# A change to a kernel

A Trainium2 kernel in raw Bass. Each change is traced through the code before it is run; then its result is given, and at the end why.

## The inputs

From the reference program:

~~~python
kernel_name = 'mk_audio_tower_d1_tok_audfeat4096_r4_644864'
~~~

The reference program's inputs, by name, type and shape:

~~~text
x: float32 [16, 64, 2048]
L0_tok_conv_in_w: float32 [128, 64, 7]
L0_tok_dw_w: float32 [128, 1, 5]
L0_tok_dw_b: float32 [128]
L0_tok_pw_w: float32 [128, 128, 1]
L0_tok_gn1_w: float32 [128]
L0_tok_gn1_b: float32 [128]
L0_tok_gn2_w: float32 [128]
L0_tok_gn2_b: float32 [128]
L0_attn_w_qa: float32 [1024, 384]
L0_attn_g_qa: float32 [384]
L0_attn_w_qb: float32 [384, 6144]
L0_attn_w_kva: float32 [1024, 192]
L0_attn_g_kva: float32 [128]
L0_attn_w_kvb: float32 [128, 8192]
L0_attn_w_o: float32 [4096, 1024]
L0_ffn_W_base: float32 [1024, 1024]
L0_ffn_b_base: float32 [1024]
L0_ffn_W_router: float32 [8, 1024]
L0_ffn_A: float32 [8, 16, 1024]
L0_ffn_B: float32 [8, 1024, 16]
~~~

## The kernel

This version passes the check below. Parts that the changes do not touch are left out, as marked.

~~~python
from contextlib import ExitStack
import concourse.bass as bass
from concourse import mybir
F32 = mybir.dt.float32
F16 = mybir.dt.float16
I32 = mybir.dt.int32
ALU = mybir.AluOpType
ACT = mybir.ActivationFunctionType
AX = mybir.AxisListType
B, CI, T, CH = 16, 64, 2048, 128
TAPS, PAD, DW_TAPS, DW_PAD = 7, 3, 5, 2
XW = T + 2 * PAD
PAIRS = (TAPS + 1) // 2
D = T // 2
P = 128
KT = D // P
QR, KVR, RD, NH = 384, 128, 64, 32
QT = QR // P
QK = RD + 128
TOK = B * CH
CHUNK = 512
HEADS = 4
GROUPS = NH // HEADS
QUAD = 4
QUADS = B // QUAD
ROUNDS = GROUPS * QUADS
RAW_Q, RAW_K, RAW_V, RAW_O, RAW_R = 0, QR, QR + P, QR + 2 * P, QR + 2 * P + D
# ... lines 28 to 37 left out
QC_S, KC_S = 2.0**6, 2.0**6
KR_S, QRO_S = 2.0**7, 2.0**7
WP_S, WR_S, M_S = 2.0**9, 2.0**8, 2.0**10
QP_S = QC_S * WP_S / 2.0**7
PR_S = 2.0**12
O_S = 2.0**8
# ... lines 44 to 60 left out
def wait_apart(eng, passed, *waits):
    for sem, value in waits:
        eng.wait_ge(sem, value)
    eng.sem_inc(passed, 1)
class Chain:
    def __init__(self, eng, sem, batch, per, passed=None):
        self.eng, self.sem, self.base, self.per, self.n = eng, sem, batch * per, per, 0
        self.passed = passed
    def __call__(self, ins, apart=True):
        self.n += 1
        assert self.n <= self.per
        ins.then_inc(self.sem, 1)
        if self.n < self.per and apart:
            if self.passed:
                wait_apart(self.eng, self.passed, (self.sem, self.base + self.n))
            else:
                self.eng.wait_ge(self.sem, self.base + self.n)
# ... lines 78 to 83 left out
def token_phase(nc, keep, raw_loaded, x_d, wc_d, wqk_d, pw_d, rows_d, params_d, consts_d, heads_d):
    AHEAD, MID, HID, PROJ, TAIL = -2, 1, 2, 3, 4
    LAST = B - 1
    with ExitStack() as ctx:
        def sb(name, shape, dt=F32):
            return ctx.enter_context(nc.sbuf_tensor(name, shape, dt))
        def pb(name):
            return ctx.enter_context(nc.psum_tensor(name, [P, CHUNK], F32))
        def sem(name):
            return ctx.enter_context(nc.semaphore(name))
        x_f = keep["wide0"]
        x_h = [keep["wide1"][:, :].bitcast(F16)[:, i * XW:(i + 1) * XW] for i in range(2)]
        x_l = [sb(f"x_l{i}", [P, XW], F16) for i in range(2)]
# ... lines 97 to 99 left out
        dw_h, dw_l = sb("dw_h", [P, D], F16), sb("dw_l", [P, D], F16)
        hid = sb("hid", [P, D])
        ht_h, ht_l = sb("ht_h", [P, D], F16), sb("ht_l", [P, D], F16)
        q_g, k_g, k_n = sb("q_g", [P, QR]), sb("k_g", [P, KVR]), sb("k_n", [P, KVR])
        diag = sb("diag", [P, P])
        kr_a, kr_b, kr2 = sb("kr_a", [P, RD]), sb("kr_b", [P, RD]), sb("kr2", [P, 2 * RD])
# ... lines 106 to 112 left out
        junk = sb("junk", [P, QR], F16)
        ss, rv, ry, rt, nrm, rinv = (sb(n, [P, 2]) for n in ("ss", "rv", "ry", "rt", "nrm", "rinv"))
        conv_ps = [pb("conv_ps0"), pb("conv_ps1")]
        stat_ps, turn_ps = pb("stat_ps"), pb("turn_ps")
        pw_ps = [pb("pw_ps0"), pb("pw_ps1")]
        q_ps, kv_ps = pb("q_ps"), pb("kv_ps")
        raw = {n: keep["resid"][:, (B - 6) * D + at:(B - 6) * D + at + width] for n, at, width in (
# ... lines 120 to 126 stand in the diff
         st1_ready, st2_ready, stat_done, s_copied, gn_step, gelu1_done, dw_step, dw_hi, dw_lo, pw_done,
         bn2_done, gelu2_done, bn3_step, ln_step, hid_done, ht_done, ht_hi, ht_lo, proj_done, ss_done,
         rms_step, rinv_done, q_taken, diag_done, kn_done, kr_step, tail1_done, tail2_done, t1_hi, t1_lo,
         kc_hi, kc_lo, t2_hi, t2_lo) = (sem(n) for n in (
             "pool_passed dve_passed zeroed zeroed_x x_loaded x_hi x_lo conv_done y1_copied bn1_done "
             "st1_ready st2_ready stat_done s_copied gn_step gelu1_done dw_step dw_hi dw_lo pw_done "
# ... lines 133 to 137 left out
        params, gains, resid = keep["params"], keep["gains"], keep["resid"]
        ident = keep["consts"][:, 0:P]
        cos, sin = keep["consts"][:, P:P + RD], keep["consts"][:, P + RD:P + 2 * RD]
# ... lines 141 to 148 left out
        def need(eng, sem, value, most):
            if isinstance(value, int):
# ... lines 151 to 153 left out
            eng.wait_ge(sem, value)
        @block.sync
        def _(sp):
            def load(b):
                sp.dma_start(x_f[0:CI, PAD:PAD + T], x_d[bass.ds(b, 1), :, :].rearrange("a c t -> (a c) t")
                             ).then_inc(x_loaded, 16)
                sp.dma_start(x_f[CI:P, PAD - 1:PAD - 1 + T],
                             x_d[bass.ds(b, 1), :, :].rearrange("a c t -> (a c) t")).then_inc(x_loaded, 16)
            sp.dma_start(raw["wc"], wc_d).then_inc(w_loaded["wc"], 16)
            sp.wait_ge(zeroed_x, 2)
            load(0)
            sp.dma_start(keep["params"][:, :], params_d).then_inc(w_loaded["params"], 16)
            sp.dma_start(raw["pw"], pw_d).then_inc(w_loaded["pw"], 16)
            sp.dma_start(raw["wqk"], wqk_d).then_inc(w_loaded["wqk"], 16)
            sp.dma_start(keep["consts"][:, :], consts_d).then_inc(w_loaded["consts"], 16)
            sp.dma_start(keep["gains"][:, :], rows_d.partition_broadcast(P)).then_inc(w_loaded["gains"], 16)
            with sp.Fori(1, B) as b:
                sp.wait_ge(x_hi, b)
                sp.wait_ge(x_lo, b)
                load(b)
            sp.wait_ge(x_hi, B)
            sp.wait_ge(x_lo, B)
            sp.dma_start(keep["wide0"][:, 0:RAW], heads_d[0, :, :]).then_inc(raw_loaded[0], 16)
            sp.wait_ge(conv_done, 4 * B)
            sp.dma_start(keep["wide1"][:, 0:RAW], heads_d[1, :, :]).then_inc(raw_loaded[1], 16)
        @block.scalar
        def _(act):
            scales = {"wc": CW_S, "pw": PW_S, "wqk": AW_S}
            def weights_high(n, at=slice(None)):
                act.wait_ge(w_loaded[n], 16)
                act.activation(keep[f"{n}_h"][:, at], raw[n][:, at], ACT.Copy, scale=scales[n]
                               ).then_inc(w_hi[n], 1)
            def x_high(b, p):
                act.wait_ge(x_loaded, b * 32 + 32)
                need(act, conv_done, b * 4 - 4, 4 * B)
                act.activation(x_h[p][:, :], x_f[:, :], ACT.Copy).then_inc(x_hi, 1)
            def copy_y1(i, p, c):
# ... lines 191 to 193 left out
                act.activation(y1[p][:, c * CHUNK:(c + 1) * CHUNK], conv_ps[c % 2][:, :], ACT.Copy
                               ).then_inc(y1_copied, 1)
                if isinstance(i, int) and i == 1:
                    weights_high("wqk", QUARTERS[c])
            def hidden_high(b, hf):
                act.wait_ge(ht_done, b * 2 + (hf + 1))
                if hf == 0:
                    need(act, proj_done, b, B)
                act.activation(ht_h[:, hf * CHUNK:(hf + 1) * CHUNK], turn_ps[:, :], ACT.Copy,
                               scale=LN_S).then_inc(ht_hi, 1)
# ... lines 204 to 212 stand in the diff
                    x_high(1, 1)
                if ok(PROJ):
                    hidden_high(i - PROJ, 0)
                if ok(0):
                    copy_y1(i, p, 1)
                if ok(PROJ):
# ... lines 219 to 226 left out
                if ok(HID):
                    b = i - HID
                    act.wait_ge(gn_step, i * GN_STEPS)
                    for hf in range(2):
                        act.activation(resid[:, bass.ds(b * D + hf * CHUNK, CHUNK)], pw_ps[hf][:, :],
                                       ACT.Gelu, bias=c12[:, 3:4], scale=c12[:, 2:3]).then_inc(gelu2_done, 1)
                if ok(TAIL):
                    b = i - TAIL
                    act.wait_ge(kn_done, b + 1)
                    act.activation(keep["kc_h"][:, bass.ds(b * P, P)], k_n[:, :], ACT.Copy, scale=KC_S
# ... lines 237 to 239 left out
                if ok(TAIL):
                    b = i - TAIL
                    act.wait_ge(tail1_done, b + 1)
                    act.activation(keep["qct_h"][:, :, bass.ds(b * P, P)],
                                   turn_ps[:, 0:QR].rearrange("p (k n) -> p k n", k=QT),
                                   ACT.Copy, scale=QC_S).then_inc(t1_hi, 1)
                    act.activation(keep["kct_h"][:, bass.ds(b * P, P)], turn_ps[:, QR:QR + P],
                                   ACT.Copy, scale=KC_S).then_inc(t1_hi, 1)
                if ok(MID):
# ... lines 249 to 251 left out
                    act.activation(dw_h[:, :], dw[:, :], ACT.Copy, scale=DW_S).then_inc(dw_hi, 1)
# ... lines 253 to 279 left out
        def _(pool):
# ... lines 281 to 284 left out
            pool.memset(keep["mean_mat"][:, :], 1.0 / P).then_inc(zeroed, 1)
# ... lines 286 to 288 left out
            def group_norms(i):
                waits = [(s_copied, i)]
                if not isinstance(i, int) or i >= 2:
                    waits.append((gelu1_done, i - MID if not isinstance(i, int) else min(i - MID, B)))
                if not isinstance(i, int) or i >= 3:
                    waits.append((gelu2_done, i * 2 - 2 * HID))
                wait_apart(pool, pool_passed, *waits)
# ... lines 296 to 306 left out
            def latent_scales(b):
                waits = [(ss_done, b * 2 + 2)]
                if not isinstance(b, int) or b >= 1:
                    waits.append((rinv_done, b))
                wait_apart(pool, pool_passed, *waits)
# ... lines 312 to 318 left out
            def layer_norm(b):
                waits = [(bn3_step, b * 3 + 3)]
                if not isinstance(b, int) or b >= 1:
                    waits.append((hid_done, b))
                wait_apart(pool, pool_passed, *waits)
# ... lines 324 to 341 left out
            pool.wait_ge(w_loaded["params"], 16)
            pipeline(pool, body, AHEAD, lags, TAIL)
        @block.vector
        def _(dve):
            dve.memset(x_f[:, 0:PAD], 0.0).then_inc(zeroed_x, 1)
            dve.memset(x_f[:, PAD - 1 + T:], 0.0).then_inc(zeroed_x, 1)
            def low(out, src, scale, high, done):
                dve.scalar_tensor_tensor(out=out, in0=src, scalar=scale, in1=high, op0=ALU.mult,
                                         op1=ALU.subtract).then_inc(done, 1)
# ... lines 351 to 353 left out
            def stats1(i, p, c):
                dve.wait_ge(y1_copied, i * 4 + (c + 1))
                dve.bn_stats(bn1[:, c, :], y1[p][:, c * CHUNK:(c + 1) * CHUNK]).then_inc(bn1_done, 1)
# ... lines 357 to 363 left out
            def tap(b, k):
                if k == 0:
                    dve.wait_ge(gelu1_done, b + 1)
                    need(dve, dw_lo, b, B)
                    dve.tensor_scalar(dw[:, :], g1[:, 0:2 * D:2], params[:, 0:1], params[:, 5:6],
                                      ALU.mult, ALU.add).then_inc(dw_step, 1)
                else:
                    dve.wait_ge(dw_step, b * DW_TAPS + k)
                    dve.scalar_tensor_tensor(out=dw[:, :], in0=g1[:, k:k + 2 * D - 1:2],
                                             scalar=params[:, k:k + 1], in1=dw[:, :],
                                             op0=ALU.mult, op1=ALU.add).then_inc(dw_step, 1)
# ... lines 375 to 378 left out
            def take_latents(b):
# ... lines 380 to 387 left out
                dve.tensor_tensor(kr_a[:, :], kv_ps[:, KVR:KVR + RD], cos, ALU.mult).then_inc(kr_step, 1)
# ... lines 389 to 398 left out
            def latent_norms(b):
# ... lines 400 to 406 left out
                dve.tensor_scalar(diag[:, :], ident, rinv[:, 0:1], None, ALU.mult).then_inc(diag_done, 1)
                dve.tensor_scalar(k_n[:, :], k_g[:, :], rinv[:, 1:2], None, ALU.mult).then_inc(kn_done, 1)
            def body(i, p, ok):
# ... lines 410 to 414 left out
                if isinstance(i, int) and i == 2:
                    for n in ("consts", "gains"):
                        dve.wait_ge(w_loaded[n], 16)
# ... lines 418 to 449 left out
                if ok(HID):
# ... lines 451 to 455 left out
                    waits = [(bn3_step, b * 3 + 2)]
                    if not isinstance(b, int) or b >= 1:
                        waits.append((ln_step, b * LN_STEPS))
                    wait_apart(dve, dve_passed, *waits)
# ... lines 460 to 463 left out
                if ok(0):
                    stats1(i, p, 3)
                    waits = [(bn1_done, i * 4 + 4)]
                    if not isinstance(i, int) or i >= 1:
                        waits.append((stat_done, i))
                    wait_apart(dve, dve_passed, *waits)
# ... lines 470 to 493 left out
            dve.wait_ge(w_loaded["params"], 16)
            pipeline(dve, body, -1, lags, TAIL)
        @block.tensor
        def _(pe):
# ... lines 498 to 543 left out
            def body(i, p, ok):
# ... lines 545 to 547 left out
                if isinstance(i, int) and i == 3:
                    pe.wait_ge(w_lo["wqk"], 4)
                    pe.wait_ge(w_loaded["consts"], 16)
# ... lines 551 to 570 left out
                if ok(TAIL):
# ... lines 572 to 578 left out
                    pe.transpose(turn_ps[:, QR:QR + P], k_n[:, :], ident).then_inc(tail1_done, 1)
                if ok(PROJ):
                    project(i - PROJ, 1)
                if ok(TAIL):
# ... lines 583 to 585 left out
                    pe.transpose(turn_ps[:, 0:P], kr2[:, :], ident).then_inc(tail2_done, 1)
# ... lines 587 to 596 left out
class Round:
    def __init__(self, eng, t, parity=None):
        self.eng, self.t, self.known, self.kept = eng, t, isinstance(t, int), {}
        self.parity = t % 2 if self.known else parity
    def held(self, name, value, most):
        if name not in self.kept:
            self.kept[name] = fresh(self.eng, value, most)
        return self.kept[name]
    @property
    def slot(self):
        return self.held("slot", self.t * QUAD, ROUNDS * QUAD)
    @property
    def group(self):
        return self.held("group", self.t // QUADS, GROUPS)
    @property
    def side(self):
        return self.held("side", (self.t // QUADS) % 2, 1)
    @property
    def tok(self):
        return self.held("tok", (self.t % QUADS) * (QUAD * P), TOK - QUAD * P)
    @property
    def half(self):
        if self.parity is not None:
            return self.parity * (HEADS * CHUNK)
        return self.held("half", (self.t % 2) * (HEADS * CHUNK), HEADS * CHUNK)
    @property
    def place(self):
        return self.held("place", self.t % HEADS, HEADS - 1)
def attention_phase(nc, keep, raw_loaded, heads_d):
    with ExitStack() as ctx:
        def sb(name, shape, dt=F32):
            return ctx.enter_context(nc.sbuf_tensor(name, shape, dt))
        def pb(name, dt=F32):
            return ctx.enter_context(nc.psum_tensor(name, [P, CHUNK], dt))
        def sem(name):
            return ctx.enter_context(nc.semaphore(name))
        raws = [keep["wide0"], keep["wide1"]]
        wp_h, wp_l = sb("wp_h", [P, 2, QT, HEADS, P], F16), sb("wp_l", [P, 2, QT, HEADS, P], F16)
# ... lines 635 to 657 stand in the diff
        EXP_SCALE = QK ** -0.5 / (QP_S * KC_S)
        block = ctx.enter_context(nc.Block())
        def rounds(eng, start, body):
            def run(t, more, parity=None):
                def at(k):
                    if isinstance(t, int) and not 0 <= t + k < ROUNDS:
                        return None
                    return Round(eng, t + k if k else t, parity if k == 0 or parity is None else 1 - parity)
                body(at(-1), at(0), at(1), more)
            start()
            run(0, True)
            with eng.Fori(1, ROUNDS - HEADS - 2, 2) as t:
                run(t, True, 1)
                run(t + 1, True, 0)
            run(ROUNDS - HEADS - 1, True)
            with eng.Fori(ROUNDS - HEADS, ROUNDS - 1) as t:
                run(t, False)
# ... lines 675 to 686 stand in the diff
                act.activation(out, src, ACT.Copy, scale=scale).then_inc(done, 1)
            def prod_high(h, p, sd, k, part, bank, fresh):
                act.wait_ge(prod_done, h * 3 + part + 1)
                if part == 0:
                    high(wp_h[:, bass.ds(sd, 1), :, bass.ds(k, 1), :].rearrange("p a t k n -> p (a t) (k n)"),
                         bank[:, 0:QR].rearrange("p (t n) -> p t n", t=QT), WP_S, prod_hi)
                    if not fresh:
                        act.wait_ge(rope_done, h * 4 - 15)
                    high(wr_h[:, bass.ds(sd, 1), :, bass.ds(k * RD, RD)].rearrange("p a t n -> p (a t) n"),
                         raws[p][:, RAW_R:RAW].rearrange("p (t n) -> p t n", t=QT), WR_S, wr_hi)
                else:
                    if not fresh:
                        act.wait_ge(out_done, h * 8 - 31)
                    high(m_h[:, bass.ds((sd * HEADS + k) * D + (part - 1) * CHUNK, CHUNK)], bank[:, :],
                         M_S, prod_hi)
            def query_high(r, j, bank=qp_ps):
                act.wait_ge(qp_done, r.slot + (j + 1))
                if not r.known or r.t >= 2:
                    act.wait_ge(s_done, r.slot - 4)
                high(qp_h[:, bass.ds(r.half + j * CHUNK, CHUNK)], bank[:, :],
                     QP_S / (QC_S * WP_S), qp_hi)
            def rope_high(s):
# ... lines 709 to 715 stand in the diff
            def start():
                for h in range(HEADS):
                    for part in range(3):
                        prod_high(h, h % 2, 0, h, part, start_banks[(3 * h + part) % 4], True)
# ... lines 720 to 727 stand in the diff
                    act.wait_ge(wr_lo, now.t + HEADS)
                    load(now.t + HEADS + 1, 1 - now.parity)
                for j in range(QUAD):
# ... lines 731 to 755 stand in the diff
            def low(out, src, scale, high, done):
                dve.scalar_tensor_tensor(out=out, in0=src, scalar=scale, in1=high, op0=ALU.mult,
                                         op1=ALU.subtract).then_inc(done, 1)
            def prod_low(h, p, sd, k, part, bank):
                dve.wait_ge(prod_hi, h * 3 + part + 1)
                if part == 0:
                    at = (slice(None), bass.ds(sd, 1), slice(None), bass.ds(k, 1), slice(None))
                    low(wp_l[at].rearrange("p a t k n -> p (a t) (k n)"),
                        bank[:, 0:QR].rearrange("p (t n) -> p t n", t=QT), WP_S,
                        wp_h[at].rearrange("p a t k n -> p (a t) (k n)"), prod_lo)
                    dve.wait_ge(wr_hi, h + 1)
                    at = (slice(None), bass.ds(sd, 1), slice(None), bass.ds(k * RD, RD))
                    low(wr_l[at].rearrange("p a t n -> p (a t) n"),
                        raws[p][:, RAW_R:RAW].rearrange("p (t n) -> p t n", t=QT), WR_S,
                        wr_h[at].rearrange("p a t n -> p (a t) n"), wr_lo)
                else:
                    at = bass.ds((sd * HEADS + k) * D + (part - 1) * CHUNK, CHUNK)
                    low(m_l[:, at], bank[:, :], M_S, m_h[:, at], prod_lo)
            def query_low(r, j, bank=qp_ps):
                dve.wait_ge(qp_hi, r.slot + (j + 1))
                at = bass.ds(r.half + j * CHUNK, CHUNK)
                low(qp_l[:, at], bank[:, :], QP_S / (QC_S * WP_S), qp_h[:, at], qp_lo)
# ... lines 778 to 783 stand in the diff
                dve.tensor_tensor(rb[:, :, 0:HR], x[:, :, HR:RD],
                                  sin[:, None, 0:HR].broadcast_to([P, HEADS, HR]), ALU.mult
                                  ).then_inc(rot_step, 1)
                dve.tensor_tensor(rb[:, :, HR:RD], x[:, :, 0:HR],
# ... lines 788 to 799 stand in the diff
                dve.scalar_tensor_tensor(out=resid[:, at], in0=out_ps[hf][:, :], scalar=1.0 / (O_S * M_S),
                                         in1=resid[:, at], op0=ALU.mult, op1=ALU.add).then_inc(out_added, 1)
            def start():
# ... lines 803 to 809 stand in the diff
                for j in range(QUAD):
                    s = now.slot + j
                    dve.wait_ge(s_done, s + 1)
                    dve.tensor_reduce(mx[:, :], s_ps[:, :].rearrange("p (h n) -> p h n", h=HEADS), AX.X,
                                      ALU.max).then_inc(max_step, 1)
                    dve.wait_ge(max_step, s * 2 + 1)
                    if before or j:
                        dve.wait_ge(exp_done, s * 4)
                    dve.tensor_scalar(nmx[:, :], mx[:, :], -EXP_SCALE, None, ALU.mult).then_inc(max_step, 1)
                    if after or j < QUAD - 1:
                        rotate(s + 1)
                    dve.wait_ge(exp_done, s * 4 + 4)
                    dve.reciprocal(rrec[:, :], rsum[:, :]).then_inc(norm_step, 1)
                    dve.wait_ge(norm_step, s * 2 + 1)
                    dve.tensor_tensor(prob[:, :, :], prob[:, :, :],
                                      rrec[:, :, None].broadcast_to([P, HEADS, P]), ALU.mult
                                      ).then_inc(norm_step, 1)
# ... lines 827 to 845 stand in the diff
                    dve.wait_ge(out_added, ROUNDS * 8)
            rounds(dve, start, body)
        @block.tensor
        def _(pe):
            def products(h, p, part, bank, free):
                raw = raws[p]
                if part == 0:
                    pe.wait_ge(raw_loaded[p], (h - p) * 8 + 16)
                if not isinstance(free, int) or free > 0:
# ... lines 855 to 859 left out
                else:
                    at = RAW_O + (part - 1) * CHUNK
                    last = pe.matmul(bank[:, :], raw[:, RAW_V:RAW_V + P], raw[:, at:at + CHUNK],
                                     start=True, stop=True)
                last.then_inc(prod_done, 1)
            def queries(r, j, bank=qp_ps, free=0):
                pe.wait_ge(prod_lo, r.group * (3 * HEADS) + (3 * j + 1))
                if not r.known or r.t or j > free:
                    pe.wait_ge(qp_lo, r.slot + (j - free))
                side, tok = fresh(pe, r.side, 1), fresh(pe, r.tok, TOK - QUAD * P)
                n = 0
                for w, q in ((wp_h, qct_h), (wp_l, qct_h), (wp_h, qct_l)):
                    for k in range(QT):
                        last = pe.matmul(bank[:, :],
                                         w[:, bass.ds(side, 1), k, j, :].rearrange("p a n -> p (a n)"),
                                         q[:, k, bass.ds(tok, CHUNK)], start=n == 0, stop=n == 3 * QT - 1)
                        n += 1
                last.then_inc(qp_done, 1)
            def rope(r, j):
                if j == 0:
                    pe.wait_ge(wr_lo, r.group * HEADS + HEADS)
                if not r.known or r.t or j:
                    pe.wait_ge(rot_step, r.slot * 4 + (4 * j - 1))
                side, tok = fresh(pe, r.side, 1), fresh(pe, r.tok, TOK - QUAD * P)
# ... lines 884 to 901 left out
            def scores(r, j, operands):
# ... lines 903 to 905 left out
                if not r.known or r.t or j:
                    pe.wait_ge(exp_done, r.slot * 4 + 4 * j)
                out = [s_ps[:, h * P:(h + 1) * P] for h in range(HEADS)]
# ... lines 909 to 912 left out
                pe.wait_ge(zt_turned, r.slot * 16 + (16 * j + 16))
                for h in range(HEADS):
                    pe.matmul(out[h], zt[:, h, :], rope_h, start=False, stop=False)
                    last = pe.matmul(out[h], zt[:, h, :], rope_l, start=False, stop=h == HEADS - 1)
                last.then_inc(s_done, 1)
            def outputs(r, j):
                pe.wait_ge(o_lo, r.slot + (j + 1))
                if j == 0:
                    pe.wait_ge(prod_lo, r.group * (3 * HEADS) + 3 * HEADS)
                side = fresh(pe, r.side, 1)
                for hf in range(2):
                    if not r.known or r.t or j:
                        pe.wait_ge(out_added, r.slot * 2 + (j * 2 + hf - 1))
                    for h in range(HEADS):
                        at = bass.ds(side * (HEADS * D) + (h * D + hf * CHUNK), CHUNK)
                        pe.matmul(out_ps[hf][:, :], ot_h[:, h, :], m_h[:, at], start=h == 0, stop=False)
                        pe.matmul(out_ps[hf][:, :], ot_h[:, h, :], m_l[:, at], start=False, stop=False)
                        last = pe.matmul(out_ps[hf][:, :], ot_l[:, h, :], m_h[:, at], start=False,
                                         stop=h == HEADS - 1)
                    last.then_inc(out_done, 1)
            def start():
# ... lines 934 to 940 stand in the diff
                for j in range(QUAD):
                    s = now.slot + j
                    scores(now, j, operands)
                    if after or j < QUAD - 1:
                        if j < QUAD - 1:
                            rope(now, j + 1)
                        else:
                            rope(after, 0)
                    if before or j:
                        if j:
# ... lines 951 to 973 stand in the diff
def ffn_phase(nc, keep, wb_d, ha_d, lb_d, bias_d, out_d):
    with ExitStack() as ctx:
        def sb(name, shape, dt=F32):
            return ctx.enter_context(nc.sbuf_tensor(name, shape, dt))
        def pb(name):
            return ctx.enter_context(nc.psum_tensor(name, [P, CHUNK], F32))
        def sem(name):
            return ctx.enter_context(nc.semaphore(name))
        stage = sb("stage", [P, KT, D])
        raw_ha, raw_lb = sb("raw_ha", [P, KT * HA]), sb("raw_lb", [P, D])
        wb_h, wb_l = sb("wb_h", [P, KT, D], F16), sb("wb_l", [P, KT, D], F16)
        ha_h, ha_l = sb("ha_h", [P, KT, HA], F16), sb("ha_l", [P, KT, HA], F16)
        lb_h, lb_l = sb("lb_h", [P, D], F16), sb("lb_l", [P, D], F16)
        bias = sb("bias", [P, D])
        hid = sb("hid2", [P, D])
        ht_h = [sb(f"fht_h{i}", [P, D], F16) for i in range(2)]
        ht_l = [sb(f"fht_l{i}", [P, D], F16) for i in range(2)]
# ... lines 991 to 1000 left out
        hwt_h, hwt_l = sb("hwt_h", [P, P], F16), sb("hwt_l", [P, P], F16)
        turn_ps = [pb("fturn0"), pb("fturn1")]
        ha_ps, hwt_ps = pb("ha_ps"), pb("hwt_ps")
        out_ps = [[pb(f"fout{i}{j}") for j in range(2)] for i in range(2)]
        (pool_passed, dve_passed, filled, powered, ln_step, coef, hid_done, biased, ht_done, ht_hi, ht_lo, ha_done, route_step, ex_done, hw_done,
         hwt_done, hwt_hi, hwt_lo, out_done, result_done, split_hi, split_lo, small_hi, small_lo) = (
            sem(n) for n in (
                "fpool_passed fdve_passed filled fpowered fln_step fcoef fhid_done biased fht_done fht_hi fht_lo ha_done route_step ex_done "
                "hw_done hwt_done hwt_hi hwt_lo fout_done result_done split_hi split_lo small_hi small_lo").split())
        stage_loaded = [sem(f"stage_loaded{k}") for k in range(KT)]
        small_loaded = [sem(f"small_loaded{i}") for i in range(3)]
        stored = [sem(f"stored{i}") for i in range(2)]
# ... lines 1013 to 1015 left out
        resid, ident = keep["resid"], keep["consts"][:, 0:P]
# ... lines 1017 to 1019 left out
        def _(sp):
            sp.dma_start(raw_ha[:, :], ha_d).then_inc(small_loaded[0], 16)
            for k in range(KT):
                sp.dma_start(stage[:, k, :], wb_d[:, k, :]).then_inc(stage_loaded[k], 16)
                if k == 3:
                    sp.dma_start(bias[:, :], bias_d.partition_broadcast(P)).then_inc(small_loaded[2], 16)
            sp.dma_start(raw_lb[:, :], lb_d).then_inc(small_loaded[1], 16)
            def store(b, p):
                sp.wait_ge(result_done, b * 2 + 2)
# ... lines 1029 to 1033 left out
            for p in range(2):
                sp.wait_ge(stored[p], B // 2 * 16)
        @block.scalar
        def _(act):
# ... lines 1038 to 1040 left out
            def split_weights(tiles):
                for k in tiles:
                    act.wait_ge(stage_loaded[k], 16)
                    act.activation(wb_h[:, k, :], stage[:, k, :], ACT.Copy, scale=AW_S).then_inc(split_hi, 1)
            def body(i, p, ok):
# ... lines 1046 to 1055 left out
                if ok(0):
# ... lines 1057 to 1059 left out
                    act.activation(hwt_h[:, :], hwt_ps[:, 0:P], ACT.Copy, scale=HW_S * UN).then_inc(hwt_hi, 1)
                if ok(-1):
                    for hf in range(2):
                        act.wait_ge(ht_done, i * 2 + hf + 3)
                        act.activation(ht_h[1 - p][:, hf * CHUNK:(hf + 1) * CHUNK], turn_ps[hf][:, :],
                                       ACT.Copy, scale=LN_S).then_inc(ht_hi, 1)
                if isinstance(i, int) and i == -1:
                    split_weights(range(EARLY, KT))
                    act.wait_ge(small_loaded[1], 16)
                    act.activation(lb_h[:, :], raw_lb[:, :], ACT.Copy, scale=LB_S).then_inc(small_hi, 1)
# ... lines 1070 to 1072 left out
        def _(pool):
            def body(i, p, ok):
                later = not isinstance(i, int)
                if ok(0):
# ... lines 1077 to 1085 left out
                    at = bass.ds(i * D, D)
                    pool.tensor_tensor(resid[:, at], resid[:, at], bias[:, :], ALU.add).then_inc(biased, 1)
# ... lines 1088 to 1091 left out
        def _(dve):
            def low(out, src, scale, high, done):
                dve.scalar_tensor_tensor(out=out, in0=src, scalar=scale, in1=high, op0=ALU.mult,
                                         op1=ALU.subtract).then_inc(done, 1)
# ... lines 1096 to 1101 left out
            def body(i, p, ok):
# ... lines 1103 to 1149 left out
                if ok(0):
# ... lines 1151 to 1153 left out
                    for hf in range(2):
                        dve.wait_ge(out_done, i * 2 + hf + 1)
                        dve.scalar_tensor_tensor(out=result[p][:, hf * CHUNK:(hf + 1) * CHUNK],
                                                 in0=out_ps[p][hf][:, :], scalar=UN,
                                                 in1=resid[:, bass.ds(i * D + hf * CHUNK, CHUNK)],
                                                 op0=ALU.mult, op1=ALU.add).then_inc(result_done, 1)
# ... lines 1160 to 1164 left out
        def _(pe):
            def body(i, p, ok):
                later = not isinstance(i, int)
                if ok(0):
# ... lines 1169 to 1180 left out
                    def base(hf, tiles):
                        for k in tiles:
                            if not later and i == 0 and hf == 0:
                                pe.wait_ge(split_lo, k + 1)
                            for n, (h, w) in enumerate(((ht_h, wb_h), (ht_h, wb_l), (ht_l, wb_h))):
                                pe.matmul(out_ps[p][hf][:, :], h[p][:, k * P:(k + 1) * P],
                                          w[:, k, hf * CHUNK:(hf + 1) * CHUNK],
# ... lines 1188 to 1191 left out
                    pe.transpose(hwt_ps[:, 0:P], hw[:, :, :].rearrange("p e r -> p (e r)"), ident
                                 ).then_inc(hwt_done, 1)
                    base(1, range(KT // 2, KT))
                if ok(-1):
                    pe.wait_ge(hid_done, i + 2)
                    for hf in range(2):
                        if later or i >= 0:
                            pe.wait_ge(ht_lo, i * 2 + hf + 1)
                        for k in range(4):
                            last = pe.transpose(turn_ps[hf][:, k * P:(k + 1) * P],
                                                hid[:, (4 * hf + k) * P:(4 * hf + k + 1) * P], ident)
                        last.then_inc(ht_done, 1)
                if ok(0):
# ... lines 1205 to 1207 left out
                    for hf in range(2):
                        sl = slice(hf * CHUNK, (hf + 1) * CHUNK)
                        pe.matmul(out_ps[p][hf][:, :], hwt_h[:, :], lb_h[:, sl], start=False, stop=False)
                        pe.matmul(out_ps[p][hf][:, :], hwt_h[:, :], lb_l[:, sl], start=False, stop=False)
                        pe.matmul(out_ps[p][hf][:, :], hwt_l[:, :], lb_h[:, sl], start=False, stop=True
                                  ).then_inc(out_done, 1)
            pe.wait_ge(small_lo, 1)
            pipeline(pe, body, -1, [-1, 0], 2)
def build(nc, x_d, wc_d, pw_d, wqk_d, rows_d, params_d, consts_d, heads_d, wb_d, ha_d, lb_d, bias_d, out_d):
    nc.disable_value_cache = True
    with ExitStack() as whole:
# ... lines 1219 to 1225 stand in the diff
            keep.update(make(first_two, [(f"wide{i}", (P, XW), F32) for i in range(2)]))
            raw_loaded = [first_two.enter_context(nc.semaphore(f"raw_loaded{i}")) for i in range(2)]
            with ExitStack() as first:
                keep.update(make(first, [
                    ("params", (P, 10), F32), ("gains", (P, QR + KVR), F32),
                    ("wc_h", (P, PAIRS * CH), F16), ("wc_l", (P, PAIRS * CH), F16),
                    ("pw_h", (P, CH), F16), ("pw_l", (P, CH), F16),
                    ("wqk_h", (P, KT * (QR + KVR + RD)), F16), ("wqk_l", (P, KT * (QR + KVR + RD)), F16)]))
# ... lines 1234 to 1238 left out
def rotary_tables(np):
    inv_freq = 1.0 / np.float32(10000.0) ** (np.arange(0, RD, 2, dtype=np.float32) / np.float32(RD))
# ... lines 1241 to 1243 left out
def kernel(**inputs):
# ... lines 1245 to 1251 left out
    wqk = wqk.reshape(KT, P, QR + KVR + RD).transpose(1, 0, 2).reshape(P, -1)
# ... lines 1253 to 1272 left out
    args = [nc.dram_tensor(n, v.shape, mybir.dt.from_np(v.dtype), kind="ExternalInput").ap()
            for n, v in arrays.items()]
    args.append(nc.dram_tensor("tower_out", (B, CH, D), F32, kind="ExternalOutput").ap())
# ... lines 1276 to 1278 left out
~~~

## The check

Each version is built for the chip and then run in the instruction-level simulator with its race detector on. The run must end, and the outputs must be finite and agree with the reference within bounds. A version can fail by a data race, a semaphore race, a deadlock, NaN or inf, wrong values, a read of memory that it has not written, or a refusal by the build. The simulator fills memory that was never written with NaN and refuses most reads of bytes that still belong to an earlier tile.

## Change 1, to the kernel above

~~~diff
--- before.py
+++ after.py
@@ -120,7 +120,6 @@
             ("wc", 0, PAIRS * CH), ("pw", PAIRS * CH, CH), ("wqk", PAIRS * CH + CH, KT * (QR + KVR + RD)))}
         w_loaded = {n: sem(f"{n}_loaded") for n in ("wc", "pw", "wqk", "consts", "params", "gains")}
         w_hi, w_lo = {n: sem(f"{n}_hi") for n in raw}, {n: sem(f"{n}_lo") for n in raw}
-        ident_done = sem("ident_done")
         quarter = KT * (QR + KVR + RD) // 4
         QUARTERS = [slice(k * quarter, (k + 1) * quarter) for k in range(4)]
         (pool_passed, dve_passed, zeroed, zeroed_x, x_loaded, x_hi, x_lo, conv_done, y1_copied, bn1_done,
@@ -204,9 +203,6 @@
             def body(i, p, ok):
                 if isinstance(i, int) and i == 0:
                     weights_high("pw")
-                if isinstance(i, int) and i == 2:
-                    act.wait_ge(w_loaded["consts"], 16)
-                    act.activation(keep["ident_h"][:, :], ident, ACT.Copy).then_inc(ident_done, 1)
                 if ok(0):
                     copy_y1(i, p, 0)
                 if isinstance(i, int) and i == 0:
@@ -635,23 +631,24 @@
         wr_h, wr_l = sb("wr_h", [P, 2, QT, HEADS * RD], F16), sb("wr_l", [P, 2, QT, HEADS * RD], F16)
         m_h, m_l = sb("m_h", [P, 2 * HEADS * D], F16), sb("m_l", [P, 2 * HEADS * D], F16)
         qp_h, qp_l = sb("qp_h", [P, 2 * HEADS * CHUNK], F16), sb("qp_l", [P, 2 * HEADS * CHUNK], F16)
-        ra, rb, rz = (sb(n, [P, HEADS, RD]) for n in ("ra", "rb", "rz"))
+        ra, rb = (sb(n, [P, HEADS, RD]) for n in ("ra", "rb"))
         z = sb("z", [P, HEADS, 2 * RD], F16)
         zt = sb("zt", [P, HEADS, P], F16)
         prob = sb("prob", [P, HEADS, P])
-        pt_h, pt_l = sb("pt_h", [P, CHUNK], F16), sb("pt_l", [P, CHUNK], F16)
+        p_h, p_l = sb("p_h", [P, CHUNK], F16), sb("p_l", [P, CHUNK], F16)
+        pt_h, pt_l = sb("pt_h", [P, HEADS, P], F16), sb("pt_l", [P, HEADS, P], F16)
         ot_h, ot_l = sb("ot_h", [P, HEADS, P], F16), sb("ot_l", [P, HEADS, P], F16)
         mx, nmx, rsum, rrec = (sb(n, [P, HEADS]) for n in ("mx", "nmx", "rsum", "rrec"))
         qp_ps, prod_ps, rope_ps = pb("qp_ps"), pb("prod_ps"), pb("rope_ps")
-        s_ps, pt_ps, out_ps = pb("s_ps"), pb("pt_ps"), [pb("out_ps0"), pb("out_ps1")]
+        s_ps, av_ps, out_ps = pb("s_ps"), pb("av_ps"), [pb("out_ps0"), pb("out_ps1")]
         start_banks = [prod_ps, s_ps, *out_ps]
         (prod_done, prod_hi, prod_lo, wr_hi, wr_lo, qp_done, qp_hi, qp_lo, rope_done, rot_step,
-         z_hi, z_lo, zt_turned, sp_passed, s_done, max_step, exp_done, norm_step, pt_done, pt_hi, pt_lo,
+         z_hi, z_lo, zt_turned, act_passed, s_done, max_step, exp_done, norm_step, p_hi, p_lo, hi_turned, lo_turned,
          av_done, o_hi, o_lo, out_done, out_added) = (sem(n) for n in (
              "prod_done prod_hi prod_lo wr_hi wr_lo qp_done qp_hi qp_lo rope_done rot_step "
-             "z_hi z_lo zt_turned sp_passed s_done max_step exp_done norm_step pt_done pt_hi pt_lo "
+             "z_hi z_lo zt_turned act_passed s_done max_step exp_done norm_step p_hi p_lo hi_turned lo_turned "
              "av_done o_hi o_lo out_done out_added").split())
-        resid, ident, ident_h = keep["resid"], keep["consts"][:, 0:P], keep["ident_h"]
+        resid = keep["resid"]
         cos, sin = keep["consts"][:, P:P + RD], keep["consts"][:, P + RD:P + 2 * RD]
         qct_h, qct_l, kct_h, kct_l = keep["qct_h"], keep["qct_l"], keep["kct_h"], keep["kct_l"]
         kc_h, kc_l, kr_h, kr_l = keep["kc_h"], keep["kc_l"], keep["kr_h"], keep["kr_l"]
@@ -675,12 +672,16 @@
             run(ROUNDS - 1, False)
         @block.sync
         def _(sp):
-            sp.wait_ge(z_lo, 1)
-            sp.dma_start_transpose(zt[:, :, :], z[:, :, :].rearrange("p h n -> p (h n)")).then_inc(zt_turned, 16)
+            def turn(s):
+                sp.wait_ge(p_hi, s + 1)
+                if not isinstance(s, int):
+                    sp.wait_ge(av_done, s)
+                sp.dma_start_transpose(pt_h[:, :, :], p_h[:, :]).then_inc(hi_turned, 16)
+                sp.wait_ge(p_lo, s + 1)
+                sp.dma_start_transpose(pt_l[:, :, :], p_l[:, :]).then_inc(lo_turned, 16)
+            turn(0)
             with sp.Fori(1, ROUNDS * QUAD) as s:
-                wait_apart(sp, sp_passed, (z_lo, s + 1), (s_done, s))
-                sp.dma_start_transpose(zt[:, :, :], z[:, :, :].rearrange("p h n -> p (h n)")
-                                       ).then_inc(zt_turned, 16)
+                turn(s)
         @block.scalar
         def _(act):
             def high(out, src, scale, done):
@@ -709,7 +710,13 @@
                 act.wait_ge(rot_step, s * 4 + 4)
                 if not isinstance(s, int) or s >= 1:
                     act.wait_ge(zt_turned, s * 16)
-                high(z[:, :, 0:RD], rz[:, :, :], QRO_S / (QC_S * WR_S), z_hi)
+                high(z[:, :, 0:RD], ra[:, :, :], QRO_S / (QC_S * WR_S), z_hi)
+            def turn_rope(s):
+                act.wait_ge(z_lo, s + 1)
+                if not isinstance(s, int) or s >= 1:
+                    act.wait_ge(s_done, s)
+                act.dma_start_transpose(zt[:, :, :], z[:, :, :].rearrange("p h n -> p (h n)")
+                                        ).then_inc(zt_turned, 16)
             def load(h, p):
                 act.dma_start(raws[p][:, 0:RAW], heads_d[bass.ds(h, 1), :, :].rearrange("a p n -> (a p) n")
                               ).then_inc(raw_loaded[p], 16)
@@ -720,8 +727,9 @@
                     if h < HEADS - 1:
                         act.wait_ge(wr_lo, h + 1)
                         load(h + 2, h % 2)
-                    query_high(Round(act, 0), h, (qp_ps, pt_ps)[h % 2])
+                    query_high(Round(act, 0), h, (qp_ps, av_ps)[h % 2])
                 rope_high(0)
+                turn_rope(0)
             def body(before, now, after, more):
                 if more and (not now.known or now.t + HEADS + 1 < NH):
                     act.wait_ge(prod_done, now.t * 3 + 3 * HEADS)
@@ -731,25 +739,27 @@
                     s = now.slot + j
                     act.wait_ge(max_step, s * 2 + 2)
                     if before or j:
-                        act.wait_ge(pt_done, s)
+                        act.wait_ge(p_lo, s)
                     for h in range(HEADS):
                         act.activation(prob[:, h, :], s_ps[:, h * P:(h + 1) * P], ACT.Exp,
                                        bias=nmx[:, h:h + 1], scale=EXP_SCALE,
                                        accum_out=rsum[:, h:h + 1]).then_inc(exp_done, 1)
                     if after or j < QUAD - 1:
                         rope_high(s + 1)
-                    act.wait_ge(pt_done, s + 1)
+                    act.wait_ge(norm_step, s * 2 + 2)
                     if before or j:
-                        act.wait_ge(av_done, s)
-                    high(pt_h[:, :], pt_ps[:, :], PR_S, pt_hi)
+                        act.wait_ge(hi_turned, s * 16)
+                    high(p_h[:, :], prob[:, :, :].rearrange("p h n -> p (h n)"), PR_S, p_hi)
+                    if after or j < QUAD - 1:
+                        turn_rope(s + 1)
                     if after:
                         query_high(after, j)
+                    if more and j:
+                        prod_high(now.t + HEADS, now.parity, now.side * -1 + 1, now.place, j - 1, prod_ps, False)
                     act.wait_ge(av_done, s + 1)
                     if before or j:
                         act.wait_ge(out_done, s * 2)
-                    high(ot_h[:, :, :].rearrange("p h n -> p (h n)"), pt_ps[:, :], O_S / (PR_S * KC_S), o_hi)
-                    if more and j:
-                        prod_high(now.t + HEADS, now.parity, now.side * -1 + 1, now.place, j - 1, prod_ps, False)
+                    high(ot_h[:, :, :].rearrange("p h n -> p (h n)"), av_ps[:, :], O_S / (PR_S * KC_S), o_hi)
             rounds(act, start, body)
         @block.vector
         def _(dve):
@@ -778,6 +788,8 @@
             HR = RD // 2
             def rotate(s):
                 dve.wait_ge(rope_done, s + 1)
+                if not isinstance(s, int) or s >= 1:
+                    dve.wait_ge(z_lo, s)
                 x = rope_ps[:, 0:HEADS * RD].rearrange("p (h n) -> p h n", h=HEADS)
                 dve.tensor_tensor(ra[:, :, :], x, cos[:, None, :].broadcast_to([P, HEADS, RD]), ALU.mult
                                   ).then_inc(rot_step, 1)
@@ -788,12 +800,10 @@
                                   sin[:, None, HR:RD].broadcast_to([P, HEADS, HR]), ALU.mult
                                   ).then_inc(rot_step, 1)
                 dve.wait_ge(rot_step, s * 4 + 3)
-                if not isinstance(s, int) or s >= 1:
-                    dve.wait_ge(z_hi, s)
-                dve.tensor_tensor(rz[:, :, :], ra[:, :, :], rb[:, :, :], ALU.add).then_inc(rot_step, 1)
+                dve.tensor_tensor(ra[:, :, :], ra[:, :, :], rb[:, :, :], ALU.add).then_inc(rot_step, 1)
             def rope_low(s):
                 dve.wait_ge(z_hi, s + 1)
-                low(z[:, :, RD:2 * RD], rz[:, :, :], QRO_S / (QC_S * WR_S), z[:, :, 0:RD], z_lo)
+                low(z[:, :, RD:2 * RD], ra[:, :, :], QRO_S / (QC_S * WR_S), z[:, :, 0:RD], z_lo)
             def add_out(r, j, hf):
                 dve.wait_ge(out_done, r.slot * 2 + (j * 2 + hf + 1))
                 at = bass.ds(r.tok * (D // P) + (j * D + hf * CHUNK), CHUNK)
@@ -803,7 +813,7 @@
                 for h in range(HEADS):
                     for part in range(3):
                         prod_low(h, h % 2, 0, h, part, start_banks[(3 * h + part) % 4])
-                    query_low(Round(dve, 0), h, (qp_ps, pt_ps)[h % 2])
+                    query_low(Round(dve, 0), h, (qp_ps, av_ps)[h % 2])
                 rotate(0)
                 rope_low(0)
             def body(before, now, after, more):
@@ -827,19 +837,21 @@
                     behind = (now, j - 1) if j else (before, QUAD - 1)
                     if behind[0]:
                         add_out(*behind, 0)
+                    dve.wait_ge(p_hi, s + 1)
+                    if before or j:
+                        dve.wait_ge(lo_turned, s * 16)
+                    low(p_l[:, :], prob[:, :, :].rearrange("p h n -> p (h n)"), PR_S, p_h[:, :], p_lo)
                     if after or j < QUAD - 1:
                         rope_low(s + 1)
                     if behind[0]:
                         add_out(*behind, 1)
-                    dve.wait_ge(pt_hi, s + 1)
-                    low(pt_l[:, :], pt_ps[:, :], PR_S, pt_h[:, :], pt_lo)
                     if after:
                         query_low(after, j)
-                    dve.wait_ge(o_hi, s + 1)
-                    low(ot_l[:, :, :].rearrange("p h n -> p (h n)"), pt_ps[:, :], O_S / (PR_S * KC_S),
-                        ot_h[:, :, :].rearrange("p h n -> p (h n)"), o_lo)
                     if more and j:
                         prod_low(now.t + HEADS, now.parity, now.side * -1 + 1, now.place, j - 1, prod_ps)
+                    dve.wait_ge(o_hi, s + 1)
+                    low(ot_l[:, :, :].rearrange("p h n -> p (h n)"), av_ps[:, :], O_S / (PR_S * KC_S),
+                        ot_h[:, :, :].rearrange("p h n -> p (h n)"), o_lo)
                 if not after:
                     for hf in range(2):
                         add_out(now, QUAD - 1, hf)
@@ -934,7 +946,7 @@
                 for h in range(HEADS):
                     for part in range(3):
                         products(h, h % 2, part, start_banks[(3 * h + part) % 4], 3 * h + part - 3)
-                    queries(Round(pe, 0), h, (qp_ps, pt_ps)[h % 2], 1)
+                    queries(Round(pe, 0), h, (qp_ps, av_ps)[h % 2], 1)
                 rope(Round(pe, 0), 0)
             def body(before, now, after, more):
                 operands = score_operands(now, 0)
@@ -951,23 +963,21 @@
                             outputs(now, j - 1)
                         else:
                             outputs(before, QUAD - 1)
-                    pe.wait_ge(norm_step, s * 2 + 2)
-                    if before or j:
-                        pe.wait_ge(o_lo, s)
-                    for h in range(HEADS):
-                        turned = pe.transpose(pt_ps[:, h * P:(h + 1) * P], prob[:, h, :], ident)
-                    turned.then_inc(pt_done, 1)
                     if after:
                         queries(after, j)
                     if j < QUAD - 1:
                         operands = score_operands(now, j + 1)
-                    pe.wait_ge(pt_lo, s + 1)
-                    at = bass.ds(now.tok + j * P, P)
-                    pe.matmul(pt_ps[:, :], kc_h[:, at], pt_h[:, :], start=True, stop=False)
-                    pe.matmul(pt_ps[:, :], kc_l[:, at], pt_h[:, :], start=False, stop=False)
-                    pe.matmul(pt_ps[:, :], kc_h[:, at], pt_l[:, :], start=False, stop=True).then_inc(av_done, 1)
                     if more and j:
                         products(now.t + HEADS, now.parity, j - 1, prod_ps, (now.t + HEADS) * 3 + (j - 1))
+                    if before or j:
+                        pe.wait_ge(o_lo, s)
+                    at = bass.ds(now.tok + j * P, P)
+                    probs_h, probs_l = (pt[:, :, :].rearrange("p h n -> p (h n)") for pt in (pt_h, pt_l))
+                    pe.wait_ge(hi_turned, s * 16 + 16)
+                    pe.matmul(av_ps[:, :], kc_h[:, at], probs_h, start=True, stop=False)
+                    pe.matmul(av_ps[:, :], kc_l[:, at], probs_h, start=False, stop=False)
+                    pe.wait_ge(lo_turned, s * 16 + 16)
+                    pe.matmul(av_ps[:, :], kc_h[:, at], probs_l, start=False, stop=True).then_inc(av_done, 1)
                 if not after:
                     outputs(now, QUAD - 1)
             rounds(pe, start, body)
@@ -1219,7 +1229,7 @@
         def make(ctx, shapes):
             return {n: ctx.enter_context(nc.sbuf_tensor(n, list(s), dt)) for n, s, dt in shapes}
         keep = make(whole, [("resid", (P, B * D), F32), ("consts", (P, P + 2 * RD), F32),
-                            ("ident_h", (P, P), F16), ("mean_mat", (P, P), F32)])
+                            ("mean_mat", (P, P), F32)])
         with ExitStack() as first_two:
             latents = [("qct", (P, QT, TOK)), ("kct", (P, TOK)), ("kc", (P, TOK)), ("kr", (P, TOK))]
             keep.update(make(first_two, [(f"{n}_{part}", s, F16) for n, s in latents for part in "hl"]))
~~~

### Trace

1. Hunks in diff order.
 - Token phase: `ident_done` goes, with ACT's consts wait and its copy into `ident_h`.
 - Attention declarations: `rz` goes; `p_h`/`p_l` [P,512] F16 are new; `pt_h`/`pt_l` become [P,4,128]; bank `pt_ps` becomes `av_ps`; semaphores are renamed or added.
 - SP: transposes `p_h` and `p_l` (`hi_turned`, `lo_turned`) instead of `z`.
 - ACT: `z_hi` reads `ra`; `turn_rope` issues the z transpose; `p_h` is made from `prob`; `prod_high` moves before the `av_done` wait.
 - DVE: rotary add is in place in `ra`; `p_l` is made from `prob`; `prod_low` moves before the `o_hi` wait.
 - PE: the four transposes go; products move before the value matmuls, which wait on the DMA semaphores.
 - build: `ident_h` goes.

2. Removed names. The printed lines leave no use of `ident_h`, `ident_done`, `rz`, `sp_passed` or `pt_done`. Does anything need ACT's removed consts wait? DVE has its own wait at i == 2 and PE has `pe.wait_ge(w_loaded["consts"], 16)` at i == 3; printed ACT code reads no other consts. The semaphore tuple and its name string list the same names in the same order. `act_passed` is unused, which is harmless.

3. Space in attention, bytes per partition.
 - Whole: resid 65536, consts 1024, mean_mat 512 = 67072.
 - Latents, high and low: qct 24576, kct 8192, kc 8192, kr 8192 = 49152.
 - wide: 2*2054*4 = 16432. Running sum 132656.
 - wp 12288, wr 6144, m 32768, qp 16384 = 67584.
 - ra, rb 2048; z 1024; zt 1024; prob 2048; p 2048; pt 2048; ot 2048 = 12288; four small ones 64.
 - Total 212592. The Trainium skill's SBUF page gives 224 KiB less 16 KiB, 212992, and calls that approximate.
 It fits by a few hundred bytes; rounding the small tiles and wide tiles to 32 bytes would add 80. The change is +2048-1024-256 = +768. Tight, yet inside the limit.

4. Operand shapes. `p_h` is [128,512] F16 and `pt_h` [128,4,128], the same pair of shapes as the `z` to `zt` transpose of the passing kernel: out[n,h,q] = in[q,h*128+n]. The old code put `prob[:, h, :]` transposed at columns h*P, so `probs_h` holds the same matrix. Two-byte dtype, SBUF destination, 128 partitions and an HWDGE issuer meet the DMA page's transpose rules. Scale `PR_S` moves before the transpose, unchanged in value; 4096 fits fp16.

5. `prob`, `p_h`, `p_l` by slot.
 - s=0: exp gives exp_done 4; DVE normalises, norm_step 2; ACT waits `norm_step, s * 2 + 2` = 2 and writes `p_h`, p_hi 1. DVE waits p_hi 1, so its own write of `prob` is complete too, then writes `p_l`, p_lo 1.
 - s=1: exp overwrites `prob` after `act.wait_ge(p_lo, s)` = 1, which implies both reads ended. `p_h` is rewritten after hi_turned 16 and p_lo 1, covering the DMA read and DVE's read. `p_l` is rewritten after lo_turned 16.
 - s=127: waits are hi_turned 2032 and lo_turned 2032, with 127 transposes each done. Counts match.

6. `pt_h`/`pt_l`. SP for s=1: p_hi 2, av_done 1, so slot 0's three matmuls are finished before either tile is overwritten. PE waits hi_turned s*16+16, then lo_turned s*16+16. Could a later DMA fill a count early? Hi(s+1) needs p_hi s+2, which ACT raises only after hi_turned (s+1)*16; lo(s+1) needs p_lo s+2, behind lo_turned (s+1)*16. One DMA is in flight per semaphore, so full counts mean landed data. `Fori(1, 128)` plus turn(0) gives 128 turns for 128 slots.

7. `z`, `zt` now from ACT. `turn_rope(0)` waits z_lo 1. `turn_rope(s+1)` in body s waits z_lo s+2 and s_done s+1; scores(s), which read `zt`, have ended. z_lo follows z_hi on DVE, so both halves of `z` are written. `rope_high(s+1)` waits zt_turned (s+1)*16 before rewriting `z`; DVE's half follows z_hi. Only ACT increments zt_turned, one DMA at a time. Closed.

8. `ra` in place. The add waits `rot_step, s * 4 + 3`, so its inputs are complete. Next rotate(s) waits z_lo s, after which ACT's read and DVE's `rope_low` read of `ra` are over; `rb`'s reader is also behind that, through z_hi and rot_step 4s. Does rotate(s+1) in body s stall DVE on itself? z_lo s+1 comes from rope_low(s), already issued in body s-1 or `start`. No stall.

9. `av_ps`. `start` uses it for queries 1 and 3. The first value matmul at s=0 skips o_lo, but `queries(after, 0)` before it waits qp_lo 4, beyond all start readers. From s=1, o_lo s covers ACT's and DVE's reads. ACT reads before o_hi and DVE after it, so the two never share the bank at once.

10. Deadlock, middle slot s of round t, j=1.
 - PE: scores(s), rope(s+1), outputs(s-1), queries, products, then the value matmul.
 - ACT: exp, rope_high(s+1), p_h, turn_rope(s+1), query_high, prod_high, av_done.
 - DVE: rotate(s+1), normalise, add_out 0, p_l, rope_low(s+1), add_out 1, query_low, prod_low, o_hi.
 ACT's turn_rope needs rope_low(s+1); that needs p_hi (already issued), lo_turned of s-1 and out_done of slot s-1; PE's outputs(s-1) needs only o_lo s from the earlier body. PE's products need earlier prod_lo and raw data requested in the previous round; ACT's prod_high needs products, issued before the value matmul. At j=2, part 1 with h=t+4 waits out_done 8t+1, given by outputs(now,0) in j=1. At j=1, part 0 waits rope_done 4t+1, long met. SP needs only p_hi, p_lo and av_done s. The chain has no cycle.

11. Two transposing streams. SP's transposes of slot s can be in flight with ACT's `zt` transpose for s+1: z_lo s+2 follows p_lo s+1, which is what releases SP's second one, and nothing awaits lo_turned in `turn_rope`. The Trainium skill's DMA page says two such streams silently corrupt both outputs on silicon. Is that a failure of this check? It is not an access to shared bytes: sources and destinations are disjoint, and every semaphore is ordered. The check is an instruction-level simulation, in which nothing printed models crossbar interleaving. It remains a real hardware hazard and the main uncertainty.

12. Weighing. No unordered bytes, miscounted semaphore, cycle or unwritten read appears. The riskiest new access is SP's overwrite of `pt_h`, closed by `sp.wait_ge(av_done, s)`. Remaining doubts are the crossbar overlap, which would show as wrong values if modelled, and the margin of a few hundred bytes. The forecast is a pass.

Verdict before the run: it passes the check (chance of passing: 79 in 100).

### Result

The version failed with a data race.

~~~text
RaceCondition: Serialization hazard (transpose DMA then transpose DMA): the earlier instruction completes at semaphore $178 >= 16 and engine Activation has only waited for $178 >= 0 when the current instruction issues; two descriptor streams (different issuing engines or SWDGE queues) may have crossbar transposes in flight at the same time. On trn2 both complete with status ok while whole source rows can land in the wrong columns of both destinations. Make that engine wait for the value the earlier instruction completes at, its full completion count: a smaller count, or waiting only until the earlier instruction has issued, is not enough.
Earlier instruction:
I-4315 :  SP DmaTransposeAnt wait:S[p_hi]>=1 out=[dt.float16@pt_h_set:[[512, 128], [128, 4], [1, 128]]] in=[dt.float16@p_h_set:[[512, 128], [1, 512]]] tile_src_rows=16 tile_src_cols=128  update:S[hi_turned]+=16
Current instruction:
I-4395 : ACT DmaTransposeAnt wait:S[s_done]>=1 out=[dt.float16@zt_set:[[512, 128], [128, 4], [1, 128]]] in=[dt.float16@z_set:[[512, 128], [1, 512]]] tile_src_rows=16 tile_src_cols=128  update:S[zt_turned]+=16
~~~

## Trying a fix

Step 11 found this: $178 is `hi_turned`, which ACT has waited for only to 0 when `turn_rope(1)` issues. `turn_rope` must wait for both SP counts; SP's later transposes already follow `zt_turned` through `scores` and `p_hi`, so only this side lacks waits.

~~~diff
--- before.py
+++ after.py
@@ -716,4 +716,6 @@
                 if not isinstance(s, int) or s >= 1:
                     act.wait_ge(s_done, s)
+                    act.wait_ge(hi_turned, s * 16)
+                    act.wait_ge(lo_turned, s * 16)
                 act.dma_start_transpose(zt[:, :, :], z[:, :, :].rearrange("p h n -> p (h n)")
                                         ).then_inc(zt_turned, 16)
~~~

For `turn_rope(s + 1)` the counts are (s+1)*16, the full completion of SP's transposes for slots 0 to s. Those need `p_hi` and `p_lo` at s+1 and `av_done` at s, all given before ACT's next action, so no cycle arises. SP's next increments need a later `p_hi`, which ACT raises after these waits, so the counts stay unambiguous. A fault hidden behind this early stop is the remaining risk. Chance of passing: 85 in 100.

The patched version passed the check.

The pass confirms that the two added waits order `turn_rope` behind SP's earlier probability transposes; no run tested either wait alone, and the patched version was not run on a chip. The patch cures the fault, because ACT now has both full counts before it issues. It gives up the overlap of the `zt` transpose for slot s+1 with SP's transposes of slot s, and keeps `turn_rope` on ACT.

## Why change 1 failed

The Trainium skill's DMA page decides the case, and the message repeats it: the DMA transposes issued from SP are one stream and those issued from ACT are another, and a later stream's transpose must wait for the earlier one's full completion count. Before the change the printed lines issued DMA transposes from SP alone, so there was one stream. On a trn2 chip the overlap can be harmful: the page measured status ok with source rows in wrong columns of both destinations.

The trace in hindsight. Step 11 went wrong in its verdict. It saw SP's transposes overlap ACT's `zt` transpose and cited the page, but then dismissed it: "It is not an access to shared bytes". It assumed without support that a check with a race detector looks only at shared bytes and that nothing models the crossbar. The page calls the overlap silent corruption and prescribes a wait, so an unordered pair was a finding.

Step 11 also named only the missing `lo_turned` wait. `hi_turned` of the same slot was equally unwaited, and its slot 0 pair is the one reported: ACT's `act.wait_ge(hi_turned, s * 16)` before `p_h` is skipped in slot 0 and later covers only the previous slot. Step 4 tested the transpose rules for dtype, destination and issuer, but not the exclusivity of streams. Step 12 ranked the hazard as a remaining doubt and wrongly called SP's overwrite of `pt_h` the riskiest new access.

The byte totals of step 3 and the counts of steps 5 to 9 hold on recount. Step 10's claim that `outputs(s-1)` "needs only o_lo s" is too narrow: it also waits for `out_added` and, at its `j == 0`, for `prod_lo`, but earlier bodies or `start` supply both, so its conclusion stands. The patched version orders the pair by waiting for both counts.

To carry over. When a change adds a second stream of transposes (another issuing engine, or a GpSimd queue of gathers with transpose), check that each transpose is ordered, directly or through a chain of waits, after the full completion count of the other stream's earlier ones, even where their buffers are disjoint.
